# A change to a kernel

A Trainium2 kernel in raw Bass. Each change is traced through the code before it is run; then its result is given, and at the end why.

## The inputs

From the reference program:

~~~python
kernel_name = 'mk_perceiver_d1_seqx_r8_464c55'
~~~

The reference program's inputs, by name, type and shape:

~~~text
x: float32 [2, 32, 512]
ctx_4096: float32 [2, 512, 512]
L0_xattn_W_lin1: float32 [64, 256]
L0_xattn_b_lin1: float32 [64]
L0_xattn_W_lin2: float32 [64, 256]
L0_xattn_b_lin2: float32 [64]
L0_xattn_W_conv1: float32 [32, 64]
L0_xattn_W_conv2: float32 [64, 64]
L0_xattn_W_conv3: float32 [32, 128]
L0_attn_up_w: float32 [128, 512]
L0_attn_gate_w: float32 [128, 512]
L0_attn_local_point: float32 [128]
L0_attn_local_approx_output: float32 [512, 128]
L0_attn_fuse_weight: float32 [512, 128, 6]
L0_attn_discount_factor: float32 [6]
L0_attn_ffn_gate_w: float32 [1248, 512]
L0_attn_ffn_up_w: float32 [1248, 512]
L0_attn_ffn_down_w: float32 [512, 1248]
L0_ffn_weight: float32 [512, 512]
L0_ffn_lora_A: float32 [8, 512, 16]
L0_ffn_lora_B: float32 [8, 16, 512]
L0_ffn_gw1: float32 [32, 512]
L0_ffn_gb1: float32 [32]
L0_ffn_ln_gamma: float32 [32]
L0_ffn_ln_beta: float32 [32]
L0_ffn_gw2: float32 [8, 32]
L0_ffn_gb2: float32 [8]
~~~

## The kernel

This version passes the check below. Parts that the changes do not touch are left out, as marked.

~~~python
import concourse.bass as bass
from concourse import mybir
from contextlib import ExitStack
F32 = mybir.dt.float32
F16 = mybir.dt.float16
BF16 = mybir.dt.bfloat16
I32 = mybir.dt.int32
ALU = mybir.AluOpType
ACT = mybir.ActivationFunctionType
AX = mybir.AxisListType.X
P = 128
B, C, N = 2, 32, 512
K = 10
LEFT = K // 2
M = 4
BITS = 10
NK = N // P
PB = 3
SLOT = 32
BLOCKS = 43
PIECES = 4
PTS = BLOCKS * PB
PTS_LAST = N - (PIECES - 1) * PTS
COLS = BLOCKS * SLOT
NC = BLOCKS * K
STEPS = 2 * B * PIECES
PERMS = ([2, 0, 3, 1], [1, 3, 0, 2])
THIRDS = [(0, 16), (16, 16), (32, 11)]
FSW = LEFT + PIECES * PTS + K
OUT_CH = [C, 2 * C]
QBUF = 5
LINE = list(range(2 * B * PIECES))
# ... lines 33 to 42 stand in the diff
               if max(LINE.index(g) - (2 if g % PIECES else 1), 0 if g < PIECES else FEATURES_AT[g // PIECES - 1]) == t]
              for t in range(LAST_STEP + 1)]
def piece_at(t):
    return LINE[t] if 0 <= t < len(LINE) else None
def pieces_up_to(t):
    return sum(g is not None for g in LINE[:max(t + 1, 0)])
def fresh(t):
    ahead = piece_at(t + 1)
    return t in FEATURES_AT and ahead is not None and ahead == PIECES * (1 + FEATURES_AT.index(t))
def value_chunks(g):
    first = B * PIECES
# ... lines 54 to 62 left out
T = B * C
# ... lines 64 to 66 left out
CONST_WIDTHS = [("own", PB), ("i10", K), ("negblk", P), ("posblk", P), ("eps", 1), ("nhalf", 1), ("point", 32),
                ("digit_w", 16), ("rep", P), ("mean0", P), ("mean1", P), ("ones", P), ("off", PB)]
CONST_AT = {name: (sum(w for _, w in CONST_WIDTHS[:i]), w) for i, (name, w) in enumerate(CONST_WIDTHS)}
CONST_W = sum(w for _, w in CONST_WIDTHS)
def gate_up(banks, j):
    n = FBANKS[j][1]
    if j == 2:
        return banks[6][0:T, 0:n], banks[6][0:T, n:2 * n]
    return banks[2 + 2 * j][0:T, 0:n], banks[3 + 2 * j][0:T, 0:n]
def perceiver_layer(nc, x, coords, consts, ident, wlin, wconv, blin, wc3, upgate, local, fuse, gate, up, ffn2a, ffn2b,
                    moe1, moe2, moe3, rowc, gw2, out):
    ctx = ExitStack()
    with ctx:
        def sb(name, shape, dt=F32):
            return ctx.enter_context(nc.sbuf_tensor(name, shape, dt))
        def sem(name):
            return ctx.enter_context(nc.semaphore(name))
        def view(t, p0, np_, off, dims):
            base = t[p0:p0 + np_, :]
            return bass.AP(base.tensor, base.offset + off, [list(base.ap[0])] + [list(d) for d in dims])
# ... lines 87 to 90 left out
        id_sb = sb("id_sb", [P, P])
# ... lines 92 to 94 left out
        x_sb = sb("x_sb", [C, B, N])
# ... lines 96 to 99 left out
        wc3_sb = sb("wc3_sb", [64, 3, C])
# ... lines 101 to 108 left out
        hs = sb("hs", [P, 2 * PTS * K])
# ... lines 110 to 113 left out
        fs = sb("fs", [P, B * FSW])
        f4 = sb("f4", [P, B * PIECES * PTS])
# ... lines 116 to 124 left out
        hm = sb("hm", [P, 2 * PTS])
# ... lines 126 to 131 left out
        mv = sb("mv", [P, 16])
# ... lines 133 to 135 left out
        ft = [sb("ft0", [C, B, N]), sb("ft1", [C, B, N]), sb("ft2", [2 * C, B, N])]
# ... lines 137 to 152 left out
        lw = [t[:, 0:8 * 256].bitcast(BF16) for t in (vt, hs)]
        def laid_over(t, *shapes):
            at, tiles = 0, []
            for parts, *dims in shapes:
                w = 1
                for d in dims:
                    w *= d
                v = t[0:parts, at:at + w]
                tiles.append(v if len(dims) == 1 else v.rearrange("p (a b) -> p a b", a=dims[0]))
                at += w
            return tiles
        moe1_w = E * R + 32
        fuse_sb, moe2_sb, moe3_sb, moe1_sb = laid_over(oh[:, :].bitcast(F32), (P, (G + 1) * N), (P, NK * N), (P, N),
                                                       (P, NK * moe1_w))
        up_sb, = laid_over(qbd[:, :].bitcast(F32), (P, NK * F))
# ... lines 168 to 175 stand in the diff
        edf = sb("edf", [P, G])
        rst = sb("rst", [T, 16])
        s_ps = ctx.enter_context(nc.psum_tensor("s_ps", [P, 3 * 512], F32))
        v_ps = ctx.enter_context(nc.psum_tensor("v_ps", [P, 2 * 512], F32))
        mt_ps = ctx.enter_context(nc.psum_tensor("mt_ps", [P, 512], F32))
        r_ps = ctx.enter_context(nc.psum_tensor("r_ps", [P, 512], F32))
        z_ps = ctx.enter_context(nc.psum_tensor("z_ps", [P, 512], F32))
        banks = [s_ps[:, 0:512], s_ps[:, 512:1024], s_ps[:, 1024:1536], v_ps[:, 0:512], v_ps[:, 512:1024],
                 mt_ps[:, :], r_ps[:, :], z_ps[:, :]]
        def later_bank_at(i):
            n = LATER_ORDER.index(i)
            return (0, 1, 2, 3, 4, 5)[n] if n < 6 else (3, 4, 5)[n % 3]
        def later_bank(i):
            return banks[later_bank_at(i)]
        ld_first = sem("ld_first")
        ld_const = sem("ld_const")
        ld_graph = sem("ld_graph")
        ld_ffn = sem("ld_ffn")
# ... lines 194 to 199 stand in the diff
        pool_step = sem("pool_step")
        pads_set = sem("pads_set")
        scaled_co = sem("scaled_co")
        co_turned = sem("co_turned")
        digits_ready = sem("digits_ready")
# ... lines 205 to 214 left out
        var_ready = sem("var_ready")
# ... lines 216 to 224 left out
        sorted_ready = sem("sorted_ready")
# ... lines 226 to 236 left out
        sub_ready = sem("sub_ready")
# ... lines 238 to 247 left out
        hs_used = sem("hs_used")
# ... lines 249 to 254 left out
        h3_ready = sem("h3_ready")
        xn_ready = sem("xn_ready")
        xn_turned = sem("xn_turned")
        xnT_ready = sem("xnT_ready")
# ... lines 259 to 286 left out
        def wait_features(eng, g):
            eng.wait_ge(fs_ready, 2 * (g // PIECES + 1))
# ... lines 289 to 292 left out
        def windows_of(eng, g):
            lb, q = divmod(g, PIECES)
            b, first = lb % B, q * PTS
            near = view(fs, 0, P, b * FSW + first, [[PB, BLOCKS], [1, PB], [1, K]])
            mid = view(f4, 0, P, b * PIECES * PTS + first, [[PB, BLOCKS], [1, PB], [0, K]])
            dst = view(qc, 0, P, (g % QBUF) * COLS, [[SLOT, BLOCKS], [K, PB], [1, K]])
            return eng.tensor_tensor(dst, near, mid, ALU.subtract)
        def wait_windows(eng, g):
            lb, q = divmod(g, PIECES)
            if q:
                eng.wait_ge(q_ready, (PIECES - 1) * lb + q)
# ... lines 304 to 306 left out
        def _(sp):
            sp.dma_start(co_sb[:], coords).then_inc(ld_first, 16)
            sp.dma_start(x_sb[:], x).then_inc(ld_first, 16)
            sp.dma_start(id_sb[:], ident).then_inc(ld_first, 16)
            sp.dma_start(cst[:], consts).then_inc(ld_const, 16)
            sp.dma_start(wlin_sb[:], wlin).then_inc(ld_graph, 16)
            sp.dma_start(wconv_sb[:], wconv).then_inc(ld_graph, 16)
            sp.dma_start(blin_sb[:], blin).then_inc(ld_graph, 16)
            sp.dma_start(wc3_sb[:], wc3).then_inc(ld_graph, 16)
            sp.dma_start(upgate_sb[:], upgate).then_inc(ld_ffn, 16)
            sp.dma_start(local_sb[:], local).then_inc(ld_ffn, 16)
            sp.dma_start(gate_sb[:], gate).then_inc(ld_ffn, 16)
            sp.dma_start(rowc_sb[:], rowc).then_inc(ld_ffn, 16)
            sp.dma_start(gw2_sb[:], gw2).then_inc(ld_ffn, 16)
            sp.wait_ge(gathered, 4)
            sp.dma_start(fuse_sb, fuse).then_inc(ld_late, 16)
# ... lines 323 to 328 stand in the diff
            sp.dma_start(ffn2_sb[:, 0:(NF - 1) * N], ffn2a).then_inc(ld_down, 16)
            sp.dma_start(ffn2_sb[0:FCH[-1][1], (NF - 1) * N:NF * N], ffn2b).then_inc(ld_down, 16)
            sp.wait_ge(y_out, 1)
            sp.dma_start(out, xn2).then_inc(stored, 16)
            sp.wait_ge(stored, 16)
        @block.gpsimd
        def _(pool):
            step = [0]
            def link(ins):
                step[0] += 1
                ins.then_inc(pool_step, 1)
                pool.wait_ge(pool_step, step[0])
# ... lines 341 to 347 left out
            pool.memset(fs[:], 0.0).then_inc(pads_set, 1)
            pool.memset(f4[:], 0.0).then_inc(pads_set, 1)
# ... lines 350 to 353 left out
            def rstd(n, col, np_):
                pool.wait_ge(var_ready, n + 1)
                t, w = col
                link(pool.tensor_tensor(t, t, eps_of(np_, w), ALU.add))
                pool.tensor_tensor(t, t, half_of(np_, w), ALU.pow).then_inc(rstd_ready, 1)
# ... lines 359 to 365 left out
            def spread_max(g):
# ... lines 367 to 369 left out
                pool.tensor_tensor(view(md, 0, P, 0, [[K, BLOCKS], [1, K]]),
                                   view(mx, 0, P, 0, [[1, BLOCKS], [0, K]]),
                                   view(cst, 0, P, CONST_AT["i10"][0], [[0, BLOCKS], [1, K]]),
                                   ALU.mult).then_inc(md_ready, 1)
            rstd(0, (mv[0:C, 1:4:2], 2), C)
            pool.wait_ge(keys_ready, 1)
            for i in range(2 * M):
                at = CONST_AT["digit_w"][0] + (i % 2) * B * M + M + i // 2
                pool.tensor_scalar(lw[1][:, i * N:(i + 1) * N], src2, cst[:, at:at + 1], None, ALU.mult)\
                    .then_inc(late_weights_ready, 1)
            windows(1)
# ... lines 381 to 400 stand in the diff
            step = [0]
            def link(ins):
                step[0] += 1
                ins.then_inc(act_step, 1)
                act.wait_ge(act_step, step[0])
# ... lines 406 to 413 left out
            def repeated_features(lb):
                b = lb % B
                act.wait_ge(rep_ready, lb + 1)
                if lb >= 2:
                    act.wait_ge(q_ready, (PIECES - 1) * (lb - 1))
                    act.wait_ge(q_first_ready, lb - 1)
                    act.wait_ge(centre_ready, lb - 1)
                at = b * PIECES * PTS
                act.activation(f4[:, at:at + N], r_ps[:, :], ACT.Copy).then_inc(rep_used, 1)
                link(act.activation(f16h[:], r_ps[:, :], ACT.Copy))
                act.activation(f16f[:, 0:N], f16h[:], ACT.Copy).then_inc(rep_used, 1)
            def sorted_features(lb):
# ... lines 426 to 429 left out
                act.activation(view(gs, 0, P, 0, [[P, NK], [1, M], [M, C]]),
                               view(z_ps, 0, P, 0, [[P, NK], [C, M], [1, C]]), ACT.Copy).then_inc(turned_ready, 1)
                act.wait_ge(sorted_ready, lb + 1)
                at = b * FSW
                act.activation(fs[:, at + LEFT:at + LEFT + N], z_ps[:, :], ACT.Copy).then_inc(fs_ready, 1)
                act.activation(fs[:, at + LEFT + N:at + FSW], view(z_ps, 0, P, N - 1, [[0, FSW - LEFT - N]]),
                               ACT.Copy).then_inc(fs_ready, 1)
            def centre_part(lb):
# ... lines 438 to 442 left out
                act.activation(gc[:, b * 2 * PTS:b * 2 * PTS + w], z_ps[:, 0:w], ACT.Copy).then_inc(gc_ready, 1)
            def front(g, h):
# ... lines 445 to 447 left out
                act.activation(view(qbd, 32 * h, 32, (g % 2) * BLOCKS * P + 32 * h, [[P, BLOCKS], [1, SLOT]]),
                               view(qc, 32 * h, 32, (g % QBUF) * COLS, [[SLOT, BLOCKS], [1, SLOT]]),
                               ACT.Copy).then_inc(bd_act_ready, 1)
            def first_of_three(g):
# ... lines 452 to 455 left out
                act.activation(view(sc, 0, P, (g % 2) * NC, [[K, BLOCKS], [1, K]]),
                               view(s_ps, 0, P, 0, [[SLOT, BLOCKS], [1, K]]), ACT.Copy,
                               scale=cst[:, o:o + 1]).then_inc(part0_ready, 1)
            def exps(g):
                act.wait_ge(sub_ready, g + 1)
# ... lines 461 to 469 left out
            def probabilities(g):
# ... lines 471 to 474 left out
                for j in range(PB):
                    act.activation(view(px, 0, P, (g % 2) * COLS + j * K, [[SLOT, BLOCKS], [1, K]]),
                                   view(pn, 0, P, 0, [[K, BLOCKS], [1, K]]), ACT.Exp,
                                   bias=cst[:, o + j:o + j + 1]).then_inc(spread_ready, 1)
            def evacuate(g, j):
                lb, q = divmod(g, PIECES)
# ... lines 481 to 483 left out
                half = q // side if lb >= B else lb
                if lb >= B and q % side == 0 and j == 0:
                    act.wait_ge(hs_used, 2 * (lb - B) + 1 + half)
                p0 = oc * (q % side)
                act.wait_ge(h_ready, 3 * g + j + 1)
# ... lines 489 to 498 stand in the diff
            repeated_features(0)
            for i in RANKS_LATER[0]:
                count_smaller(8 + i // 2, later_bank(i))
            sorted_features(0)
# ... lines 503 to 508 left out
            for t in range(LAST_STEP + 1):
                ahead, now, last, second, third = (piece_at(t + i) for i in (1, 0, -1, -2, -3))
                feats = 1 + FEATURES_AT.index(t) if t in FEATURES_AT else None
                if last is not None:
                    first_of_three(last)
                if second is not None and not (t - 1 in FEATURES_AT and t - 1 not in TAIL_AT):
# ... lines 515 to 520 left out
                if third is not None:
                    evacuate(third, 0)
                    evacuate(third, 1)
                if second is not None:
                    probabilities(second)
                if ahead is not None and not fresh(t):
                    front(ahead, 0)
                urgent = feats and t in TAIL_AT
                if urgent:
# ... lines 530 to 532 left out
                if last is not None:
                    exps(last)
                if third is not None and not urgent:
                    evacuate(third, 2)
                if ahead is not None and not fresh(t):
                    front(ahead, 1)
                if feats and not urgent:
                    logs(last)
                    repeated_features(feats)
                if urgent:
# ... lines 543 to 551 stand in the diff
                act.wait_ge(gu_ready, j + 1)
                if j >= 1:
                    act.wait_ge(gu_used, j)
                act.activation(sig[:, 0:n], gate_up(banks, j)[0], ACT.Exp, scale=-1.0).then_inc(gu_exp, 1)
            act.wait_ge(top_exp_in, 1)
            act.activation(mo[:, 200:201], mo[:, 199:200], ACT.Exp).then_inc(top_exp, 1)
        @block.vector
        def _(dve):
            step = [0]
            def link(ins):
                step[0] += 1
                ins.then_inc(dve_step, 1)
                dve.wait_ge(dve_step, step[0])
            def mark(ins):
                step[0] += 1
                ins.then_inc(dve_step, 1)
            def settle():
                dve.wait_ge(dve_step, step[0])
            v = dve
            norm = [0]
            def wait_rstd():
                norm[0] += 1
                dve.wait_ge(rstd_ready, norm[0])
            dve.wait_ge(ld_first, 48)
            lo, hi, rng, rc, sca, er = (qs[:, i:i + 1] for i in range(6))
            link(v.tensor_reduce(lo, co_sb[:], AX, ALU.min))
            link(v.tensor_reduce(hi, co_sb[:], AX, ALU.max))
            link(v.tensor_tensor(rng, hi, lo, ALU.subtract))
            link(v.tensor_scalar(rng, rng, 1e-6, None, ALU.add))
            link(v.reciprocal(rc, rng))
            link(v.tensor_scalar(sca, rc, float(2 ** BITS - 1), None, ALU.mult))
            v.tensor_scalar(co_sb[:], co_sb[:], lo, sca, ALU.subtract, ALU.mult).then_inc(scaled_co, 1)
            def ln_stats(src):
                for b in range(B):
                    link(v.bn_stats(bst[0:C, 6 * b:6 * b + 6], src[:, b, :]))
                    v.bn_aggr(mv[0:C, 2 * b:2 * b + 2], bst[0:C, 6 * b:6 * b + 6]).then_inc(
                        var_ready if b == B - 1 else dve_step, 1)
# ... lines 589 to 607 left out
            for c in range(3):
                for o in range(2):
                    d = c if c == 2 else c ^ o
                    src = view(qv, 0, P, 24 + d, [[3, B], [6, NK]])
# ... lines 612 to 635 left out
            X = [kx[:, 32 * (2 - c) + 16:32 * (2 - c) + 32] for c in range(3)]
# ... lines 637 to 643 left out
            at = ma.offset - kt.offset
# ... lines 645 to 661 left out
            for i in range(5):
                ins = v.tensor_copy(view(dg, 0, P, 8 * i, [[1, M], [4, B], [40, NK]]),
# ... lines 664 to 667 left out
            ins.then_inc(digits_ready, 1)
# ... lines 669 to 680 left out
            v.tensor_scalar(src2[0:40, :], src2[0:40, :], 1.0, None, ALU.add).then_inc(keys_ready, 1)
            dve.wait_ge(keys_ready, 1)
            for i in range(2 * M):
                m, part = divmod(i, 2)
                at = CONST_AT["digit_w"][0] + part * B * M + m
# ... lines 686 to 692 left out
            for ins in ln_apply(ft[0], x_sb):
                ins.then_inc(ft_ready, 1)
# ... lines 695 to 705 left out
            def one_hot(b):
# ... lines 707 to 710 left out
                for m in range(M):
                    for k in range(NK):
                        i = (b * M + m) * NK + k
                        at = ((b * NK + k) * M + m) * N
# ... lines 715 to 722 left out
            def split_features(lb):
# ... lines 724 to 726 left out
                split([fpartb[:, i * P:(i + 1) * P] for i in range(3)], [frest[:, i * P:(i + 1) * P] for i in range(2)],
                      z_ps[:, 0:P]).then_inc(parts_ready, 1)
            def split_weights():
                link(split([wparts[:, i * 96:(i + 1) * 96] for i in range(3)],
                           [frest[:, i * P:i * P + 96] for i in range(2)], wnb[:]))
                for half in range(3):
                    for h in range(4):
                        v.tensor_copy(view(wv, 32 * h, 32, half * 3 * P + 32 * h, [[P, 3], [1, 32]]),
                                      view(wparts, 32 * h, 32, 32 * half, [[96, 3], [1, 32]])).then_inc(wv_ready, 1)
            def turn_values(g, third):
# ... lines 737 to 741 left out
                for half in range(halves):
                    c = value_chunks(g) + halves * third + half
                    dve.wait_ge(v_ready, c + 1)
                    at = (g % 2) * 2 * COLS + t0 * oc + half * SLOT
                    v.transpose(view(vt, 0, P, at, [[oc, n], [1, SLOT]]), v_ps[:, (c % 2) * 512:(c % 2) * 512 + n * SLOT])\
                     .then_inc(vt_ready, 1)
            def compact(g):
# ... lines 749 to 753 left out
                for j in (1, 2):
                    link(v.scalar_tensor_tensor(flat, view(s_ps, 0, P, j * K, [[SLOT, BLOCKS], [1, K]]),
                                                cst[:, m0 + j:m0 + j + 1], flat, ALU.mult, ALU.add))
                v.tensor_reduce(mx[:], flat, AX, ALU.max).then_inc(max_ready, 1)
            def subtract(g):
                dve.wait_ge(mt_ready, g + 1)
                own = sc[:, (g % 2) * NC:(g % 2) * NC + NC]
                v.tensor_tensor(own, own, mt_ps[:, 0:NC], ALU.add).then_inc(sub_ready, 1)
            def first_windows(g):
                b = g // PIECES % B
                wait_features(dve, g)
                link(windows_of(v, g))
                for i in range(LEFT):
                    w = LEFT - i
                    at = (g % QBUF) * COLS + (i // PB) * SLOT + (i % PB) * K
                    ins = v.tensor_tensor(view(qc, 0, P, at, [[1, w]]),
                                          view(fs, 0, P, b * FSW + LEFT + i + LEFT, [[0, w]]),
                                          view(f4, 0, P, b * PIECES * PTS + i, [[0, w]]), ALU.subtract)
                    if i < LEFT - 1:
                        mark(ins)
                settle()
                ins.then_inc(q_first_ready, 1)
# ... lines 776 to 782 left out
            def logits(g):
# ... lines 784 to 786 left out
                v.scalar_tensor_tensor(pn[:], sc[:, (g % 2) * NC:(g % 2) * NC + NC], SCALE, lr[:], ALU.mult,
                                       ALU.subtract).then_inc(logit_ready, 1)
            def records(layer, half, width, split_, short):
                last = half == layer
                for i in range(split_):
                    a = half * width + i * width // split_
                    z = half * width + (short if last and i == split_ - 1 else (i + 1) * width // split_)
# ... lines 794 to 803 stand in the diff
                    dve.wait_ge(ft_ready, 2 + lb)
# ... lines 805 to 830 stand in the diff
                    n = 0
                    for half in range(halves):
                        for np_, a, z in records(l, half, PTS, 1, PTS_LAST):
                            mark(v.bn_stats(bsm[0:np_, 18 * j + 6 * n:18 * j + 6 * n + 6], t[0:np_, a:z]))
                            n += 1
                settle()
                mark(v.bn_aggr(mv[:, 10:12], bsm[:, 18:18 + 6 * n]))
                mark(v.bn_aggr(mv[:, 8:10], bsm[:, 0:6 * n]))
                link(v.bn_aggr(mv[:, 0:2], bst[:, 0:6 * (3 * halves + 1)]))
# ... lines 840 to 848 stand in the diff
                dve.wait_ge(stat_mean, 2 * lb + 1)
                link(v.tensor_copy(mv[:, 4:5], mt_ps[:, 440:441]))
                link(v.tensor_tensor(mv[:, 5:6], mv[:, 10:11], mv[:, 4:5], ALU.subtract))
                v.scalar_tensor_tensor(mv[:, 2:3], mv[:, 5:6], mv[:, 5:6], mv[:, 1:2], ALU.mult, ALU.add)\
                 .then_inc(stat_in, 1)
            def tail_variance(lb):
                dve.wait_ge(stat_mean, 2 * lb + 2)
                v.tensor_copy(mv[:, 3:4], mt_ps[:, 440:441]).then_inc(var_ready, 1)
                link(v.tensor_tensor(mv[:, 4:5], mv[:, 4:5], bv_sb[:, lb // B:lb // B + 1], ALU.add))
            def tail_norm(lb):
                l, b = divmod(lb, B)
                w = (1 + l) * PTS
                wait_rstd()
                link(v.tensor_scalar(hn[:, 0:w], hm[:, 0:w], mv[:, 4:5], mv[:, 3:4], ALU.subtract, ALU.mult))
                oc = OUT_CH[l]
                for q in range(PIECES):
                    p0 = 32 * q if l == 0 else 64 * (q % 2)
                    o = 0 if l == 0 else (q // 2) * PTS
                    n = PTS if q < PIECES - 1 else PTS_LAST
                    src = hn[p0:p0 + oc, o:o + n]
                    ins = v.scalar_tensor_tensor(ft[l + 1][:, b, q * PTS:q * PTS + n], src, 0.2, src,
                                                 ALU.mult, ALU.max)
                    if q < PIECES - 1:
                        mark(ins)
                settle()
                ins.then_inc(ft_ready, 1)
# ... lines 875 to 881 left out
            for i in RANKS_LATER[2]:
                if i % 2:
                    count_below(16 + i, later_bank(i))
            front(0, 2)
# ... lines 886 to 907 stand in the diff
                if t in TAIL_AT[:B]:
                    tail(lb)
                    logits(second)
                    tail_mean(lb)
                    turn_values(second, 0)
                    tail_variance(lb)
                    turn_values(second, 1)
                    tail_norm(lb)
                    split_features(1 + FEATURES_AT.index(t))
                    compact(last)
                    turn_values(second, 2)
                    subtract(last)
                else:
                    if last is not None:
                        compact(last)
# ... lines 923 to 929 stand in the diff
                        turn_values(second, 2)
                for g in WINDOWS_AT[t]:
                    if g % PIECES == 0:
                        first_windows(g)
                if ahead is not None and not fresh(t):
                    front(ahead, 2)
                    front(ahead, 3)
# ... lines 937 to 944 stand in the diff
                    tail_norm(lb)
                if t == FEATURES_AT[0] - 1:
                    one_hot(1)
# ... lines 948 to 956 stand in the diff
            up, delta, power, keep, tmp = col[0], col[1], col[2], col[3], col[4:4 + G]
            link(v.tensor_copy(up, banks[0][:, 0:T]))
            link(v.tensor_scalar(delta, banks[1][:, 0:T], local_sb[:, 0:1], None, ALU.subtract))
            link(v.scalar_tensor_tensor(keep, delta, -2.5, up, ALU.is_ge, ALU.mult))
            link(v.scalar_tensor_tensor(keep, delta, 2.5, keep, ALU.is_le, ALU.mult))
            link(v.tensor_copy(power, delta))
            for m in range(G):
                if m:
                    link(v.tensor_tensor(power, power, delta, ALU.mult))
                ins = v.scalar_tensor_tensor(tmp[m], power, edf[:, m:m + 1], up if m < 4 else keep,
                                             ALU.mult, ALU.mult)
                if m < G - 1:
                    link(ins)
            ins.then_inc(tmp_ready, 1)
            def act_turned(j):
# ... lines 972 to 975 left out
                v.tensor_copy(actT[:, c0:c0 + whole, :], view(banks[j % 2], 0, P, 0, [[T, whole], [1, T]]))\
                 .then_inc(actT_ready, 1)
                if whole < nb:
                    w = n - whole * P
                    v.tensor_copy(actT[0:w, c0 + whole, :], banks[j % 2][0:w, whole * T:nb * T]).then_inc(actT_ready, 1)
            for j, (f0, n, _) in enumerate(FBANKS):
                gate_ps, up_ps = gate_up(banks, j)
                dve.wait_ge(gu_exp, j + 1)
                s_ = sig[:, 0:n]
                link(v.tensor_scalar(s_, s_, 1.0, None, ALU.add))
                link(v.reciprocal(s_, s_))
                link(v.tensor_tensor(s_, gate_ps, s_, ALU.mult))
                v.tensor_tensor(act_rows[:, f0:f0 + n], up_ps, s_, ALU.mult).then_inc(gu_used, 1)
                if j >= 1:
# ... lines 990 to 996 stand in the diff
            v.tensor_scalar(xn2, x2, rst[:, 0:1], rst[:, 1:2], ALU.subtract, ALU.mult).then_inc(xn2_ready, 1)
            dve.wait_ge(xn2_turned, 1)
            v.tensor_copy(xnT, view(v_ps, 0, P, 0, [[T, NK], [1, T]])).then_inc(xn2T_ready, 1)
            dve.wait_ge(moe_h, 1)
            h = mo[:, 0:32]
            g_b1, gam, bet, g_b2, rev = (rowc_sb[:, a:a + w] for a, w in ((0, 32), (32, 32), (64, 32), (96, E), (96 + E, E)))
            link(v.tensor_tensor(h, banks[0][0:T, E * R:E * R + 32], g_b1, ALU.add))
            link(v.bn_stats(rst[:, 4:10], h))
            v.bn_aggr(rst[:, 2:4], rst[:, 4:10]).then_inc(var_ready, 1)
            wait_rstd()
            link(v.tensor_scalar(h, h, rst[:, 2:3], rst[:, 3:4], ALU.subtract, ALU.mult))
            link(v.tensor_tensor(h, h, gam, ALU.mult))
            link(v.tensor_tensor(h, h, bet, ALU.add))
            v.tensor_scalar(h, h, 0.0, None, ALU.max).then_inc(moe_relu, 1)
            dve.wait_ge(moe_relu_turned, 1)
            v.tensor_copy(hT, banks[1][0:32, 0:T]).then_inc(moe_hT, 1)
# ... lines 1013 to 1015 left out
            link(v.tensor_tensor(gt, banks[2][0:T, 0:E], g_b2, ALU.add))
# ... lines 1017 to 1019 left out
            for k in range(2):
                link(v.tensor_scalar(eq, gt, top[:, k:k + 1], None, ALU.is_equal))
                if k == 1:
                    link(v.tensor_tensor(eq, eq, free, ALU.mult))
                link(v.tensor_tensor(pk, eq, rev, ALU.mult))
                link(v.tensor_reduce(mo[:, 80 + k:81 + k], pk, AX, ALU.max))
                link(v.tensor_scalar(one[:, 8 * k:8 * k + 8], rev, mo[:, 80 + k:81 + k], None, ALU.is_equal))
                if k == 0:
                    link(v.tensor_scalar(free, one[:, 0:8], -1.0, 1.0, ALU.mult, ALU.add))
            v.tensor_copy(mo[:, 110:126], one).then_inc(picks_ready, 1)
            v.tensor_tensor(mo[:, 199:200], top[:, 1:2], top[:, 0:1], ALU.subtract).then_inc(top_exp_in, 1)
            dve.wait_ge(top_exp, 1)
            link(v.tensor_scalar(mo[:, 201:202], mo[:, 200:201], 1.0, None, ALU.add))
# ... lines 1033 to 1041 left out
            v.tensor_tensor(view(mo, 0, T, 256, [[R, E], [1, R]]), view(s_ps, 0, T, 0, [[R, E], [1, R]]),
                            view(mo, 0, T, 130, [[1, E], [0, R]]), ALU.mult).then_inc(lora_ready, 1)
            dve.wait_ge(lora_turned, 1)
            v.tensor_copy(tT, banks[1][:, 128:128 + T]).then_inc(lora_T, 1)
            dve.wait_ge(moe_out, 1)
            v.tensor_tensor(xn2, z_ps[0:T, :], x2, ALU.add).then_inc(y_out, 1)
        @block.tensor
        def _(pe):
            mm = pe.matmul
# ... lines 1051 to 1068 left out
            def differences(b, m, k, bank):
                pe.wait_ge((weights_ready, late_weights_ready)[b], 2 * m + 2)
                for part in range(2):
                    at = (2 * m + part) * N + k * P
                    last = mm(bank, lw[b][:, at:at + P], rhs2[:], start=part == 0, stop=part == 1)
                return last
            for i in range(16):
# ... lines 1076 to 1080 left out
                differences(0, *divmod(i, NK), banks[i % 8]).then_inc(diff_d_ready if i % 2 else diff_a_ready, 1)
# ... lines 1082 to 1094 left out
            def repeat_features(lb):
# ... lines 1096 to 1100 left out
                mm(r_ps[:, :], const("rep")[0:C, :], ft[l][:, b, :], start=True, stop=True).then_inc(rep_ready, 1)
# ... lines 1102 to 1117 left out
            def sort_features(lb):
# ... lines 1119 to 1121 left out
                last.then_inc(sorted_ready, 1)
# ... lines 1123 to 1145 left out
            def row_max(g):
                pe.wait_ge(md_ready, g + 1)
                if g >= 1:
                    pe.wait_ge(sub_ready, g)
                mm(mt_ps[:, 0:NC], negones, md[:], start=True, stop=True).then_inc(mt_ready, 1)
            def row_sum(g):
# ... lines 1152 to 1154 left out
                at = LINE.index(g) + 1
                made = sum(t_ < at or at == t_ in TAIL_AT for t_ in FEATURES_AT)
                pe.wait_ge(rep_used, 2 * (1 + made))
                mm(r_ps[:, 0:NC], posones, ex[:], start=True, stop=True).then_inc(sum_ready, 1)
            def project(g, i):
                halves = 1 + g // (B * PIECES)
                j, half = divmod(i, halves)
# ... lines 1162 to 1167 left out
                variant = 0 if halves == 1 else 1 + half
                for part in range(3):
                    w = (variant * 3 + part) * P
                    o = (g % QBUF) * COLS + t0 * SLOT
                    last = mm(v_ps[:, (c % 2) * 512:(c % 2) * 512 + n * SLOT], wv[:, w:w + P],
                              qc[:, o:o + n * SLOT], start=part == 0, stop=part == 2)
                last.then_inc(v_ready, 1)
            def attend(g, j):
                lb, q = divmod(g, PIECES)
# ... lines 1177 to 1180 left out
                at = LINE.index(g) + 3
                if j == 0:
                    pe.wait_ge(spread_ready, 3 * (g + 1))
                    pe.wait_ge(vt_ready, value_chunks(g + 1))
                    pe.wait_ge(gc_ready, 1 + sum(t_ + (t_ == FEATURES_AT[0]) < at for t_ in FEATURES_AT))
                    if at - 1 == FEATURES_AT[0]:
# ... lines 1187 to 1190 left out
                for t in range(n):
                    w = vt[:, (g % 2) * 2 * COLS + (t0 + t) * oc:(g % 2) * 2 * COLS + (t0 + t + 1) * oc]
                    a = (g % 2) * COLS + (t0 + t) * SLOT
                    last = mm(z_ps[p0:p0 + oc, t * PB * K:(t + 1) * PB * K], w, px[:, a:a + PB * K],
                              start=True, stop=True)
                last.then_inc(h_ready, 1)
            def conv3(b, parts):
# ... lines 1198 to 1214 stand in the diff
                    .then_inc(stat_mean, 1)
            def later_differences(part):
                for i in RANKS_LATER[part]:
                    n = LATER_ORDER.index(i)
                    before = [j for j in LATER_ORDER[:n] if later_bank_at(j) == later_bank_at(i)]
                    if before:
                        same = [j for j in LATER_ORDER[:LATER_ORDER.index(before[-1]) + 1] if j % 2 == before[-1] % 2]
# ... lines 1222 to 1232 left out
            for t in range(LAST_STEP + 1):
                now, last, second, third = (piece_at(t - i) for i in range(4))
                feats = 1 + FEATURES_AT.index(t) if t in FEATURES_AT else None
                def values(j):
                    if second is not None:
                        halves = 1 + second // (B * PIECES)
                        for i in range(halves * j, halves * j + halves):
                            project(second, i)
                def outputs(j):
                    if third is not None:
                        attend(third, j)
                tail = TAIL_AT.index(t) if t in TAIL_AT else None
                urgent = feats and tail is not None
# ... lines 1246 to 1248 left out
                values(0)
                outputs(1)
                if urgent:
                    average(tail, 0)
                values(1)
                if urgent:
                    average(tail, 1)
                    outputs(2)
                    values(2)
                    turn_features(feats)
                    repeat_features(feats)
                    gather(feats)
                    row_max(last)
                    sort_features(feats)
# ... lines 1263 to 1270 stand in the diff
                    pe.wait_ge(counted_a, 16)
                if now is not None:
                    scores(now)
                if now == 0:
                    later_differences(3)
                    pe.wait_ge(counted_d, 16)
                if feats and not urgent:
                    turn_features(feats)
                    repeat_features(feats)
                    gather(feats)
                if urgent:
# ... lines 1282 to 1302 stand in the diff
                    last = mm(banks[j][:, 0:T], upgate_sb[:, k, j * S:(j + 1) * S], xnT[:, k, :],
                              start=k == 0, stop=k == NK - 1)
            last.then_inc(gp_ready, 1)
            def hidden(j):
                f0, n, _ = FBANKS[j]
                for which, bank in enumerate(gate_up(banks, j)):
                    for k in range(NK):
                        w = up_sb[:, k * F + f0:k * F + f0 + n] if which else gate_sb[:, k, f0:f0 + n]
                        last = mm(bank, xnT[:, k, :], w, start=k == 0, stop=k == NK - 1)
                last.then_inc(gu_ready, 1)
            def turn_hidden(j):
# ... lines 1314 to 1318 left out
                for i in range((n + P - 1) // P):
                    w = min(P, n - i * P)
                    last = pe.transpose(banks[j % 2][0:w, i * T:(i + 1) * T], act_rows[:, f0 + i * P:f0 + i * P + w],
                                        id_sb[0:T, 0:T])
                last.then_inc(act_in, 1)
            def down(j):
                _, n, c0 = FBANKS[j]
                pe.wait_ge(actT_ready, j + 1 if j < 2 else 4)
                for i in range(c0, c0 + (n + P - 1) // P):
                    w = FCH[i][1]
                    last = mm(z_ps[0:T, :], actT[0:w, i, :], ffn2_sb[0:w, i * N:(i + 1) * N],
# ... lines 1330 to 1360 left out
            pe.transpose(banks[1][0:32, 0:T], mo[:, 0:32], id_sb[0:T, 0:T]).then_inc(moe_relu_turned, 1)
            pe.wait_ge(moe_hT, 1)
            mm(banks[2][0:T, 0:E], hT, gw2_sb[:], start=True, stop=True).then_inc(moe_gates, 1)
# ... lines 1364 to 1369 left out
            pe.transpose(banks[1][:, 128:128 + T], mo[:, 256:256 + P], id_sb[0:T, 0:T]).then_inc(lora_turned, 1)
            pe.wait_ge(lora_T, 1)
            mm(z_ps[0:T, :], tT, moe3_sb, start=False, stop=True).then_inc(moe_out, 1)
# ... lines 1373 to 1408 left out
def kernel(**inputs):
# ... lines 1410 to 1415 left out
    def rows(v):
        return np.broadcast_to(v, (T, v.shape[0]))
# ... lines 1418 to 1458 left out
~~~

## The check

Each version is built for the chip and then run in the instruction-level simulator with its race detector on. The run must end, and the outputs must be finite and agree with the reference within bounds. A version can fail by a data race, a semaphore race, a deadlock, NaN or inf, wrong values, a read of memory that it has not written, or a refusal by the build. The simulator fills memory that was never written with NaN and refuses most reads of bytes that still belong to an earlier tile.

## Change 1, to the kernel above

~~~diff
--- before.py
+++ after.py
@@ -33,10 +33,9 @@
 RANKS_LATER = [[0, 2, 4, 6, 8, 10], [1, 3, 5], [7, 12, 9, 14], [11, 13, 15]]
 LATER_ORDER = sum(RANKS_LATER, [])
 TAIL_AT = [LINE.index(PIECES * i + PIECES - 1) + 4 for i in range(2 * B)]
-TAIL_AT[B] += 1
-HALF_AT = [LINE.index(PIECES * i + 1) + 4 for i in range(B, 2 * B)]
-CONV3_AT = LINE.index(2 * B * PIECES - 1) + 1
-ROWS_AT = CONV3_AT + 2
+TAIL_AT[B] += 2
+HALF_AT = {LINE.index(PIECES * i + 2 * half + 1) + 4: (i, half) for i in range(B, 2 * B) for half in range(2)
+           if (i, half) != (2 * B - 1, 1)}
 FEATURES_AT = [2] + TAIL_AT[:B]
 LAST_STEP = TAIL_AT[-1]
 WINDOWS_AT = [[g for g in range(2, STEPS)
@@ -168,8 +167,8 @@
         ffn2_sb, = laid_over(vt, (P, NF * N))
         act_rows, sig, hT, tT = laid_over(hs, (T, F), (T, 512), (32, T), (P, T))
         x2, xn2, mo, gp = laid_over(px, (T, N), (T, N), (T, N), (P, 12 * T))
-        x1, = laid_over(f4, (C, B, N))
-        h3, = laid_over(fs, (C, B, N))
+        x1, = laid_over(f4, (T, N))
+        h3, = laid_over(fs, (T, N))
         xr, = laid_over(gs, (T, N))
         xnT, = laid_over(f16h[:, :].bitcast(F32), (P, NK, T))
         actT, = laid_over(qc[:, :].bitcast(F32), (P, NF, T))
@@ -194,6 +193,7 @@
         ld_late = sem("ld_late")
         ld_down = sem("ld_down")
         ld_up = sem("ld_up")
+        ld_x_rows = sem("ld_x_rows")
         stored = sem("stored")
         dve_step = sem("dve_step")
         act_step = sem("act_step")
@@ -323,6 +323,9 @@
             sp.dma_start(moe1_sb, moe1).then_inc(ld_late, 16)
             sp.dma_start(moe2_sb, moe2).then_inc(ld_late, 16)
             sp.dma_start(moe3_sb, moe3).then_inc(ld_late, 16)
+            sp.wait_ge(sorted_ready, 2 * B)
+            for b in range(B):
+                sp.dma_start(xr[b * C:b * C + C, :], x[:, b, :]).then_inc(ld_x_rows, 16)
             sp.wait_ge(s_ready, STEPS)
             sp.dma_start(up_sb, up).then_inc(ld_up, 16)
             sp.wait_ge(h_ready, 3 * STEPS)
@@ -381,20 +384,15 @@
             for t in range(LAST_STEP + 1):
                 if piece_at(t - 1) is not None and t not in TAIL_AT[:B]:
                     spread_max(piece_at(t - 1))
-                if t == ROWS_AT:
-                    for i in range(2):
-                        rstd(4 + i, (mv[0:C, 13:14], 1), C)
                 if t in TAIL_AT:
-                    rstd(6 if t == LAST_STEP else 1 + TAIL_AT.index(t), (mv[:, 3:4], 1), P)
+                    rstd(1 + TAIL_AT.index(t), (mv[:, 3:4], 1), P)
                 if t in TAIL_AT[:B]:
                     spread_max(piece_at(t - 1))
                 for g in WINDOWS_AT[t]:
                     if g % PIECES:
                         windows(g)
-            for i in range(2):
-                rstd(7 + i, (mv[0:C, 15:16], 1), C)
-            rstd(9, (rst[:, 1:2], 1), T)
-            rstd(10, (rst[:, 3:4], 1), T)
+            for i, col in enumerate((11, 13, 1, 3)):
+                rstd(5 + i, (rst[:, col:col + 1], 1), T)
         @block.scalar
         def _(act):
             nc.scalar.preload_act_table_set("natural_log_exp_and_others")
@@ -489,10 +487,6 @@
                 o = half * PTS * K + t0 * PB * K
                 act.activation(hs[p0:p0 + oc, o:o + n * PB * K], z_ps[p0:p0 + oc, 0:n * PB * K], ACT.Copy)\
                    .then_inc(hs_ready, 1)
-            def rows_turned(b):
-                act.wait_ge(xn_turned, b + 1)
-                act.activation(xnT[:, :, b * C:b * C + C], view(banks[2], 0, P, b * C, [[T, NK], [1, C]]), ACT.Copy)\
-                   .then_inc(xnT_ready, 1)
             for i in range(8):
                 count_smaller(i, banks[2 * i % 8])
             act.wait_ge(pads_set, 11)
@@ -543,9 +537,8 @@
                     centre_part(feats)
                 elif t - 1 == FEATURES_AT[0]:
                     centre_part(1)
-                if t == ROWS_AT:
-                    rows_turned(0)
-            rows_turned(1)
+            act.wait_ge(xn_turned, 1)
+            act.activation(xnT, view(banks[2], 0, P, 0, [[T, NK], [1, T]]), ACT.Copy).then_inc(xnT_ready, 1)
             act.wait_ge(ld_ffn, 80)
             act.activation(edf[:], local_sb[:, 1:1 + G], ACT.Exp, scale=-1.0).then_inc(edf_ready, 1)
             for j, (_, n, _) in enumerate(FBANKS):
@@ -794,10 +787,6 @@
                     yield P, a, z
                 if last:
                     yield P - OUT_CH[layer], half * width + short, (half + 1) * width
-            def half_maxima(lb, half):
-                at = (half if lb >= B else lb) * PTS * K
-                return v.tensor_reduce(hm[:, half * PTS:half * PTS + PTS], view(hs, 0, P, at, [[K, PTS], [1, K]]),
-                                       AX, ALU.max)
             def tail_half(lb, half):
                 l = lb // B
                 if half == 0:
@@ -805,26 +794,25 @@
                 dve.wait_ge(hs_ready, 3 * PIECES * (lb + 1) - (6 if half < l else 0))
                 at = (half if l else lb) * PTS * K
                 pts = slice(half * PTS, half * PTS + PTS)
-                if half < l:
-                    mark(half_maxima(lb, half))
+                mark(v.tensor_reduce(hm[:, pts], view(hs, 0, P, at, [[K, PTS], [1, K]]), AX, ALU.max))
                 mark(v.tensor_reduce(hb[:, pts], view(hs, 0, P, at, [[K, PTS], [1, K]]), AX, ALU.add))
                 shift = at - half * PTS * K
                 for i, (np_, a, z) in enumerate(records(l, half, PTS * K, 3, PTS_LAST * K)):
                     n = 3 * half + i
                     ins = v.bn_stats(bst[0:np_, 6 * n:6 * n + 6], hs[0:np_, shift + a:shift + z])
-                    if half < l and i == 2:
-                        ins.then_inc(hs_used, 1)
-                        dve.wait_ge(hs_used, 2 * (lb - B) + 3)
-                    else:
+                    if i < 2 + (half == l):
                         mark(ins)
+                settle()
+                ins.then_inc(hs_used, 1)
+                dve.wait_ge(hs_used, lb + 1 if l == 0 else 2 * (lb - B) + 3 + half)
             def tail(lb):
                 l, b = divmod(lb, B)
                 halves = 1 + l
                 w = halves * PTS
                 dve.wait_ge(gc_ready, lb + 1)
                 centre = gc[:, b * 2 * PTS:b * 2 * PTS + w]
-                tail_half(lb, l)
-                settle()
+                if (lb, l) not in HALF_AT.values():
+                    tail_half(lb, l)
                 link(v.tensor_scalar(hb[:, 0:w], hb[:, 0:w], 1.0 / K, None, ALU.mult))
                 link(v.tensor_tensor(hu[:, 0:w], hb[:, 0:w], centre, ALU.add))
                 for j, t in enumerate((hb, hu)):
@@ -840,9 +828,6 @@
                 v.tensor_copy(mv[:, 2:3], mv[:, 10:11]).then_inc(stat_in, 1)
                 link(v.tensor_tensor(mv[:, 1:2], mv[:, 1:2], mv[:, 9:10], ALU.subtract))
                 mark(v.tensor_tensor(mv[:, 1:2], mv[:, 1:2], mv[:, 11:12], ALU.add))
-                half_maxima(lb, l).then_inc(hs_used, 1)
-                settle()
-                dve.wait_ge(hs_used, lb + 1 if l == 0 else 2 * (lb - B) + 4)
                 link(v.tensor_tensor(hm[:, 0:w], hm[:, 0:w], centre, ALU.add))
                 v.tensor_scalar(hm[:, 0:w], hm[:, 0:w], bv_sb[:, l:l + 1], None, ALU.add).then_inc(gc_used, 1)
             def tail_mean(lb):
@@ -886,22 +871,6 @@
             front(0, 3)
             for i in RANKS_LATER[3]:
                 count_below(16 + i, later_bank(i))
-            def row_stats(src, at):
-                link(v.bn_stats(rst[0:C, 4:10], src))
-                v.bn_aggr(mv[0:C, at:at + 2], rst[0:C, 4:10]).then_inc(var_ready, 1)
-            def rows(b):
-                dve.wait_ge(h3_ready, b + 1)
-                h, x_, at = h3[:, b, :], x1[:, b, :], 12 + 2 * b
-                mean, root = mv[0:C, at:at + 1], mv[0:C, at + 1:at + 2]
-                row_stats(banks[b][0:C, :], at)
-                wait_rstd()
-                link(v.tensor_scalar(h, banks[b][0:C, :], mean, root, ALU.subtract, ALU.mult))
-                link(v.scalar_tensor_tensor(h, h, 0.2, h, ALU.mult, ALU.max))
-                link(v.tensor_tensor(x_, x_sb[:, b, :], h, ALU.add))
-                row_stats(x_, at)
-                mark(v.tensor_copy(xr[C * b:C * b + C, :], x_))
-                wait_rstd()
-                v.tensor_scalar(h, x_, mean, root, ALU.subtract, ALU.mult).then_inc(xn_ready, 1)
             for t in range(LAST_STEP + 1):
                 ahead, last, second = (piece_at(t + i) for i in (1, -1, -2))
                 lb = TAIL_AT.index(t) if t in TAIL_AT else None
@@ -923,7 +892,11 @@
                     if second is not None:
                         logits(second)
                         turn_values(second, 0)
+                        if lb == B:
+                            tail(lb)
                         turn_values(second, 1)
+                        if lb == B:
+                            tail_mean(lb)
                     if last is not None:
                         subtract(last)
                     if second is not None:
@@ -937,8 +910,11 @@
                 if t in FEATURES_AT and lb is None:
                     split_features(1 + FEATURES_AT.index(t))
                 if t in HALF_AT:
-                    tail_half(B + HALF_AT.index(t), 0)
-                if lb is not None and t not in TAIL_AT[:B]:
+                    tail_half(*HALF_AT[t])
+                if lb == B:
+                    tail_variance(lb)
+                    tail_norm(lb)
+                if lb == 2 * B - 1:
                     tail(lb)
                     tail_mean(lb)
                     tail_variance(lb)
@@ -948,9 +924,20 @@
                 if fresh(t):
                     front(ahead, 2)
                     front(ahead, 3)
-                if t == ROWS_AT:
-                    rows(0)
-            rows(1)
+            def row_stats(src, at):
+                link(v.bn_stats(rst[:, 4:10], src))
+                v.bn_aggr(rst[:, at:at + 2], rst[:, 4:10]).then_inc(var_ready, 1)
+            dve.wait_ge(h3_ready, 1)
+            h3_ps = banks[0][0:T, :]
+            row_stats(h3_ps, 10)
+            wait_rstd()
+            link(v.tensor_scalar(h3, h3_ps, rst[:, 10:11], rst[:, 11:12], ALU.subtract, ALU.mult))
+            link(v.scalar_tensor_tensor(h3, h3, 0.2, h3, ALU.mult, ALU.max))
+            dve.wait_ge(ld_x_rows, 32)
+            link(v.tensor_tensor(x1, xr, h3, ALU.add))
+            row_stats(x1, 12)
+            wait_rstd()
+            v.tensor_scalar(h3, x1, rst[:, 12:13], rst[:, 13:14], ALU.subtract, ALU.mult).then_inc(xn_ready, 1)
             dve.wait_ge(gp_ready, 1)
             dve.wait_ge(edf_ready, 1)
             col = [gp[:, i * T:(i + 1) * T] for i in range(12)]
@@ -990,7 +977,7 @@
                     act_turned(j - 1)
             act_turned(2)
             dve.wait_ge(y_ready, 1)
-            link(v.tensor_tensor(x2, z_ps[0:T, :], xr, ALU.add))
+            link(v.tensor_tensor(x2, z_ps[0:T, :], x1, ALU.add))
             link(v.bn_stats(rst[:, 4:10], x2))
             v.bn_aggr(rst[:, 0:2], rst[:, 4:10]).then_inc(var_ready, 1)
             wait_rstd()
@@ -1198,17 +1185,8 @@
                 pe.wait_ge(ft_ready, 5 + (2 in parts and b))
                 for j in parts:
                     kk = 64 if j == 2 else 32
-                    last = mm(banks[b][0:C, :], wc3_sb[0:kk, j, :], ft[j][0:kk, b, :], start=j == 0, stop=j == 2)
-                if 2 in parts:
-                    last.then_inc(h3_ready, 1)
-            def turn_rows(b):
-                pe.wait_ge(xn_ready, b + 1)
-                if b:
-                    pe.wait_ge(xnT_ready, 1)
-                for k in range(NK):
-                    last = pe.transpose(banks[2][:, k * T + b * C:k * T + b * C + C], h3[:, b, k * P:(k + 1) * P],
-                                        id_sb[0:C, 0:C])
-                last.then_inc(xn_turned, 1)
+                    last = mm(banks[0][b * C:b * C + C, :], wc3_sb[0:kk, j, :], ft[j][0:kk, b, :], start=j == 0, stop=j == 2)
+                return last
             def average(lb, r):
                 pe.wait_ge(stat_in, 2 * lb + r + 1)
                 mm(mt_ps[:, 440:441], const(f"mean{lb // B}"), mv[:, 2:3], start=True, stop=True)\
@@ -1263,8 +1241,12 @@
                 else:
                     if last is not None:
                         row_max(last)
+                    if tail == B:
+                        average(tail, 0)
                     outputs(2)
                     values(2)
+                    if tail == B:
+                        average(tail, 1)
                 if last is not None:
                     row_sum(last)
                 if now == 0:
@@ -1282,21 +1264,19 @@
                     centre(feats)
                 elif t - 1 == FEATURES_AT[0]:
                     centre(1)
-                if tail is not None and not urgent:
-                    if last is not None:
-                        pe.wait_ge(sub_ready, last + 1)
+                if tail == 2 * B - 1:
                     average(tail, 0)
                     average(tail, 1)
-                if t == CONV3_AT:
+                if t == LAST_STEP - 1:
                     pe.wait_ge(max_ready, STEPS)
-                if t == CONV3_AT + 1:
                     conv3(0, [0, 1, 2])
-                if t == ROWS_AT:
                     conv3(1, [0, 1])
-                    turn_rows(0)
-            conv3(1, [2])
-            turn_rows(1)
-            pe.wait_ge(xnT_ready, 2)
+            conv3(1, [2]).then_inc(h3_ready, 1)
+            pe.wait_ge(xn_ready, 1)
+            for k in range(NK):
+                last = pe.transpose(banks[2][:, k * T:(k + 1) * T], h3[:, k * P:(k + 1) * P], id_sb[0:T, 0:T])
+            last.then_inc(xn_turned, 1)
+            pe.wait_ge(xnT_ready, 1)
             pe.wait_ge(ld_ffn, 80)
             for j in range(2):
                 for k in range(NK):
~~~

### Trace

1. Hunks in order.
 - Constants: `TAIL_AT[B]` moves by 2 instead of 1; `HALF_AT` becomes a dict from step to (layer-batch, half); `CONV3_AT` and `ROWS_AT` go.
 - `x1` over `f4` and `h3` over `fs` change shape to (T, N).
 - New semaphore `ld_x_rows`; SP loads `x` into `xr` after `sorted_ready`.
 - Pool: the row `rstd` calls move after the loop, on `rst` columns 11, 13, 1, 3.
 - ACT: one `rows_turned` copy of `xnT` after the loop.
 - DVE: `half_maxima` folds into `tail_half`; `hs_used` increments once per `tail_half`; `tail` may skip its own half.
 - DVE loop: `tail(B)` and `tail_mean(B)` go between `turn_values`; `tail_variance(B)` and `tail_norm(B)` go after the `HALF_AT` line. Row work moves after the loop on T rows; `x2` reads `x1`.
 - PE: `conv3` writes both batches into `banks[0]`; one turn of rows; `average` for `tail == B` sits around `outputs(2)`/`values(2)`; `conv3` runs at `LAST_STEP - 1`, except `conv3(1, [2])`, which runs after the loop.

2. Schedule constants. With `PIECES`=4, `B`=2, `LINE`=0..15, `TAIL_AT` starts as 7, 11, 15, 19, and `TAIL_AT[2] += 2` gives [7, 11, 17, 19]. `LAST_STEP` is 19 and `FEATURES_AT` is [2, 7, 11]. `HALF_AT` keys: (2,0) at 9+4=13, (2,1) at 11+4=15, (3,0) at 13+4=17; (3,1) is excluded. Step 17 is therefore both the tail step of lb=2 and the half step of (3,0).

3. `hs_used` counts. Calls of `tail_half`: (0,0), (1,0), (2,0), (2,1), (3,0), (3,1), giving values 1 to 6. The self-waits are `lb + 1` = 1, 2 and `2 * (lb - B) + 3 + half` = 3, 4, 5, 6. ACT's `act.wait_ge(hs_used, 2 * (lb - B) + 1 + half)` asks for 1, 2, 3, 4 before overwriting regions last read by (0,0), (1,0), (2,0), (2,1). Each increment now also follows the maxima read, which sits behind `settle()`. The counts agree.

4. `hs_ready` supply. (2,0) waits 36-6=30, pieces 0..9, the last evacuated at step 12; (2,1) waits 36, piece 11 at step 14; (3,0) waits 48-6=42, piece 13 at step 16. Each is supplied by ACT steps before the reader's own step, so these waits can be met.

5. Does PE's new `average` placement lock against DVE at step 17? `last` is `piece_at(16)`, None; `second` is 15. DVE: `turn_values(15,0)`, `tail(2)` (which raises `stat_in` to 5), `turn_values(15,1)`, `tail_mean(2)`. PE: `values(0)`, `outputs(1)`, `values(1)`, `average(2,0)` waiting `stat_in` 5, `outputs(2)`, `values(2)`, `average(2,1)` waiting 6. `tail_mean` waits `stat_mean` 5, which `average(2,0)` gives, then raises `stat_in` to 6. DVE's `turn_values(15,2)` follows the projection from `values(2)`. No cycle shows in these lines.

6. DVE after that in step 17. The printed order is:
 `if t in HALF_AT: tail_half(*HALF_AT[t])`, then `if lb == B: tail_variance(lb); tail_norm(lb)`.
 At t=17 this runs `tail_half(3, 0)` first, then `tail_variance(2)` and `tail_norm(2)`. What does `tail_half(3, 0)` wait for? Its body has `if half == 0:` followed by `dve.wait_ge(ft_ready, 2 + lb)`, so it waits for `ft_ready` ≥ 5.

7. Who raises `ft_ready` to 5? The printed increments are `for ins in ln_apply(ft[0], x_sb): ins.then_inc(ft_ready, 1)` and one per `tail_norm`. The body of `ln_apply` is left out, so its count needs a check from the consumers. `conv3` waits `5 + (2 in parts and b)`: 5 before reading `ft[2][:, 0, :]`, written by `tail_norm(2)`, and 6 before `ft[2][:, 1, :]`, written by `tail_norm(3)`. Four `tail_norm` calls must bring the total to 6 exactly at the last, so `ln_apply` yields two. Values: 2 after it, 3 and 4 after lb=0 and 1, 5 after `tail_norm(2)`, 6 after `tail_norm(3)`.

8. The same pattern for other calls: (0,0) waits 2; (1,0) waits 3, after `tail_norm(0)` at step 7; (2,0) waits 4 at step 13, after `tail_norm(1)` at step 11. For (3,0) the wait of 5 needs `tail_norm(2)`, whose increment is issued by DVE itself, later in DVE's stream. In the earlier version `tail_norm(2)` ran at step 16 and the half at step 17, so that wait was already met. Now both fall on step 17 in the opposite order.

9. Could another engine supply the fifth increment? Every printed `ft_ready` increment is in the vector block, and the value 5 stands for `tail_norm(2)`'s output. DVE waits in program order; the Trainium skill describes VectorE's queue as strict FIFO, so `tail_norm(2)` cannot pass the wait. DVE stands at `ft_ready` = 4, asking for 5. Pool then stands in `rstd(3, ...)` for `var_ready`, since `tail_variance(2)` is not reached, and PE at step 18 stands in `conv3(0, ...)` on the same `ft_ready` 5.

10. A second fault lies behind the first: `tail_half(3, 0)` writes `hm[:, 0:PTS]`, while `tail_norm(2)` still reads `hm[:, 0:w]` with w=2·PTS. Even with the wait passed, half of lb=2's maxima would be replaced. That would be wrong values, reached later than the stall.

11. Remaining places. SP loads `xr`, laid over `gs`, after `sorted_ready` 4, the last sort; the `ld_x_rows` total is 32 and DVE waits 32. `conv3` outputs go to partitions 0..31 and 32..63 of `banks[0]`, which are separate quadrants, so the `first_mm` zero regions stay apart, as the Trainium skill's PSUM page states. Pool's four row `rstd` calls use n=5..8, after 0 and 1..4, and DVE makes nine `wait_rstd` calls: `ln_apply`'s presumed first, four tails, two rows, `x2` and the gate norm. These counts agree.

12. Weighing: steps 6 to 9 give a wait that its own engine satisfies only later, on every schedule. The `hm` overwrite comes after it and is not reached. The forecast is a hang at step 17 of DVE.

Verdict before the run: it deadlocks (chance of passing: 3 in 100).

### Result

The version deadlocked.

~~~text
DeadlockException: Deadlock detected!
simulate(): machine quiescent with 55 timeline(s) still parked — deadlock:
  core 0 I-1854: parked on SemWait { wait: SyncWait { sync_type: semaphore, id: 128, ant_name: Some("ft_ready"), wait_mode: sem_ge_imm, wait_value: Some(5), wait_reg: None }, receive_overhead_ns: 11 }
  core 0 I-215: parked on SemWait { wait: SyncWait { sync_type: semaphore, id: 126, ant_name: Some("var_ready"), wait_mode: sem_ge_imm, wait_value: Some(4), wait_reg: None }, receive_overhead_ns: 35 }
  core 0 I-5014: parked on SemWait { wait: SyncWait { sync_type: semaphore, id: 128, ant_name: Some("ft_ready"), wait_mode: sem_ge_imm, wait_value: Some(5), wait_reg: None }, receive_overhead_ns: 29 }
[cut]
~~~

## Trying a fix

Steps 6 to 9 found it: `ft_ready` 5 is the wait of `tail_half(3, 0)` and of `conv3`, `var_ready` 4 that of `rstd(3, ...)`. The list is cut. `tail_norm(2)` must come first in step 17; that order also cures step 10's `hm` overwrite, unlike a dropped wait.

~~~diff
--- before.py
+++ after.py
@@ -910,9 +910,9 @@
                 if t in FEATURES_AT and lb is None:
                     split_features(1 + FEATURES_AT.index(t))
-                if t in HALF_AT:
-                    tail_half(*HALF_AT[t])
                 if lb == B:
                     tail_variance(lb)
                     tail_norm(lb)
+                if t in HALF_AT:
+                    tail_half(*HALF_AT[t])
                 if lb == 2 * B - 1:
                     tail(lb)
~~~

`tail_variance(2)` needs `stat_mean` 6 from `average(2, 1)`, and `tail_norm(2)` needs only Pool's `rstd(3, ...)`; neither needs `tail_half(3, 0)`. The `hs_used` order stays the same, and `hn` is computed behind `link` before `hm` is rewritten. What remains is a fault that the stall hid after step 17: the rows now laid over `fs`, `f4` and `gs`, or the shared `banks[0]`. The printed counts agree there, so passing is likely. Chance of passing: 86 in 100.

The patched version passed the check.

The run confirms that the stall on `ft_ready` is gone and that none hides behind it in the simulator; the patched version was not run on a chip. The swap cures the fault. It gives up no usable overlap, since `tail_half(3, 0)` asks for the value that `tail_norm(2)` raises anyway. Moving that half to step 18 in `HALF_AT` is another place to mend. `ld_x_rows` and the shared `banks[0]` passed only together with the rest.

## Why change 1 failed

The rule comes from the code: an engine that waits for an increment which only its own later instruction makes stops on every schedule. Before change 1, `TAIL_AT[B] += 1` put `tail_norm(2)` at step 16 and the half of (3, 0) at step 17, so the value had been raised a step earlier.

A chip would hang too (not run): the Trainium skill's page on debugging hangs lists unsatisfiable semaphore waits as a cause.

The trace in hindsight. The forecast was right. Steps 6 to 9 decided it, and step 9 also foresaw where Pool and PE would stand.

Step 3 is false where it says the maxima read "sits behind `settle()`". In `tail_half` the maxima `tensor_reduce` and the last `bn_stats` are both issued before `settle()`, and the `hs_used` increment rides on that `bn_stats`. The counts 1 to 6 stand.

Step 7 infers `ln_apply`'s two increments, and step 11 presumes its `wait_rstd`, from left-out lines; the message's 5 agrees with the first.

Step 10's second fault, `hm[:, 0:PTS]` overwritten before `tail_norm(2)` reads it, is real in the code, but no run reached it.

To carry over. When a schedule change alters the order in which one engine issues two stages, within a step or across steps, list the semaphore value that the earlier-issued stage waits for, and check that reaching it does not need an increment issued by the later stage on that engine.
